# A change to a kernel

A Trainium2 kernel in raw Bass. Each change is traced through the code before it is run; then its result is given, and at the end why.

## The inputs

From the reference program:

~~~python
kernel_name = 'mk_vit_tower_cls_d2_tok_img1024_r4_d69e80'
~~~

The reference program's inputs, by name, type and shape:

~~~text
x: float32 [8, 512, 256, 4]
cls_tok: float32 [1, 1, 256]
L0_tok_weight: float32 [256, 4]
L0_tok_weighted_sum: float32 [256, 256]
L0_attn_sf_w: float32 [256, 256]
L0_attn_sf_b: float32 [256]
L0_attn_mask: float32 [256, 256]
L0_attn_wq: float32 [256, 256]
L0_attn_bq: float32 [256]
L0_attn_wk: float32 [256, 256]
L0_attn_bk: float32 [256]
L0_attn_wv: float32 [256, 256]
L0_attn_bv: float32 [256]
L0_attn_wo: float32 [256, 256]
L0_attn_bo: float32 [256]
L0_attn_ff1_w: float32 [1024, 256]
L0_attn_ff1_b: float32 [1024]
L0_attn_ff2_w: float32 [256, 1024]
L0_attn_ff2_b: float32 [256]
L0_attn_g1: float32 [256]
L0_attn_b1: float32 [256]
L0_attn_g2: float32 [256]
L0_attn_b2: float32 [256]
L0_attn_g3: float32 [256]
L0_attn_b3: float32 [256]
L0_ffn_w_gate: float32 [704, 256]
L0_ffn_w_up: float32 [704, 256]
L0_ffn_w_down: float32 [256, 704]
L1_attn_w_in: float32 [1024, 256]
L1_attn_b_in: float32 [1024]
L1_attn_w_conv: float32 [512, 1, 4]
L1_attn_b_conv: float32 [512]
L1_attn_w_xproj: float32 [32, 512]
L1_attn_w_dt: float32 [16, 512]
L1_attn_b_dt: float32 [16]
L1_attn_w_out: float32 [256, 512]
L1_ffn_W_qkv: float32 [256, 768]
L1_ffn_b_qkv: float32 [768]
L1_ffn_W_gate: float32 [256, 8]
L1_ffn_b_gate: float32 [8]
L1_ffn_W_experts: float32 [8, 256, 256]
L1_ffn_b_experts: float32 [8, 256]
~~~

## The kernel

This version passes the check below. Parts that the changes do not touch are left out, as marked.

~~~python
import concourse.bass as bass
from concourse import mybir
from contextlib import ExitStack
import numpy as np
FP32 = mybir.dt.float32
BF16 = mybir.dt.bfloat16
U32 = mybir.dt.uint32
ALU = mybir.AluOpType
ACT = mybir.ActivationFunctionType
AX = mybir.AxisListType.X
P = 128
B, S, D, DP1 = 8, 512, 256, 4
KD = D // P
# ... lines 14 to 16 left out
BLK = 16
DI, DS, DC = 2 * D, 16, 4
E = 8
TB = S // P
NT = 1 + B * TB
TOK = NT * P
EPS = 1e-5
COLS, _at = {}, 0
for _name, _n in (("g1", 2), ("b1", 2), ("g2", 2), ("b2", 2), ("g3", 2), ("b3", 2), ("bq", 2), ("bk", 2),
                  ("ff1_b", 8), ("b_in", 4), ("b_conv", 4), ("w_conv", 16), ("bq1", 2), ("bk1", 2)):
    COLS[_name] = (_at, _n)
    _at += _n
NCOLS = _at
def tiles():
    for s in range(NT):
        yield s, s % 2, s // 2
# ... lines 33 to 43 left out
def past(eng, sem, value):
    if not isinstance(value, int) or value > 0:
        eng.wait_ge(sem, value)
class Chain:
    def __init__(self, eng, sem, base=0):
        self.eng, self.sem, self.base, self.n = eng, sem, base, 0
    def did(self, ins):
        ins.then_inc(self.sem, 1)
        self.n += 1
    def wait(self):
        self.eng.wait_ge(self.sem, self.base + self.n)
    def link(self, ins):
        self.did(ins)
        self.wait()
# ... lines 58 to 61 left out
    def sb(self, name, shape, dt=FP32):
        return self.ctx.enter_context(self.nc.sbuf_tensor(f"{self.name}_{name}", shape, dt))
    def sem(self, name):
        self.used.append(self.nc.alloc_semaphore(f"{self.name}_{name}"))
        return self.used[-1]
# ... lines 67 to 78 left out
def col(env, name, k=0):
    a, n = COLS[name]
    return env.cols[:, a + k:a + k + 1]
class Ahead:
    def __init__(self, region, sem):
        self.region, self.sem, self.at, self.loads = region, sem, 0, []
# ... lines 85 to 108 left out
        for dst, src in self.loads:
            sp.dma_start(dst, src).then_inc(self.sem, 16)
    def wait(self, eng):
        eng.wait_ge(self.sem, 16 * len(self.loads))
# ... lines 113 to 117 left out
        s_in = a.sem("in")
# ... lines 119 to 143 left out
    ps = env.ps
# ... lines 145 to 151 left out
        bias = a.sb("bias", [P, D])
# ... lines 153 to 155 left out
        zT = a.sb("zT", [P, 2, D])
        st = a.sb("st", [P, 6])
        mv = a.sb("mv", [P, 2, 2])
        rs = a.sb("rs", [P, 2, 2])
        t1 = a.sb("t1", [P, 4])
        s_w, s_fold, s_bias, s_wr, s_bc = (a.sem(n) for n in ("w", "fold", "bias", "wr", "bc"))
        s_xin = a.sems("xin", 4)
        s_tok0 = a.sem("tok0")
        s_tok, s_h, s_stat, s_rs, s_x0, s_x0b, s_z, s_T, s_zT, s_sf, s_x, c_dve, c_pool = (
            a.sem(n) for n in ("tok", "h", "stat", "rs", "x0", "x0b", "z", "T", "zT", "sf", "x", "c_dve", "c_pool"))
# ... lines 166 to 228 left out
            def take_zT(s, u):
                act.wait_ge(s_T, s + 1)
                if known(s) >= 2:
                    act.wait_ge(s_sf, s - 1)
                nc.scalar.copy(zT[:, u, :], ps[:, 2 + u, 0:D]).then_inc(s_zT, 1)
# ... lines 234 to 296 left out
        self.nc, self.env = nc, env
        self.st = a.sb("st", [P, 2, 6])
        self.mv = a.sb("mv", [P, 2, 2])
        self.rs = a.sb("rs", [P, 2])
        self.ve = a.sb("ve", [P, 2])
        self.z = a.sb("z", [P, 2, D])
        self.s_stat, self.s_rs, self.s_z, self.c_dve, self.c_pool = (
            a.sem(n) for n in ("stat", "rs", "z", "c_ln", "c_rs"))
    def on_pool(self, pool, s, u):
        nc, env = self.nc, self.env
        pool.wait_ge(self.s_stat, s + 1)
        if known(s) >= 2:
            pool.wait_ge(self.s_z, s - 1)
        nc.gpsimd.tensor_tensor(self.ve[:, u:u + 1], self.mv[:, u, 1:2], env.eps[:, :], ALU.add).then_inc(self.c_pool, 1)
        pool.wait_ge(self.c_pool, s + 1)
        nc.gpsimd.tensor_tensor(self.rs[:, u:u + 1], self.ve[:, u:u + 1], env.mhalf[:, :], ALU.pow).then_inc(self.s_rs, 1)
    def stats(self, dve, src, s, u):
        nc, env = self.nc, self.env
        nc.vector.bn_stats(self.st[:, u, :], src).then_inc(self.c_dve, 1)
        dve.wait_ge(self.c_dve, s + 1)
        nc.vector.memset(env.gap[0:1, :], 0.0)
        nc.vector.bn_aggr(self.mv[:, u, :], self.st[:, u, :]).then_inc(self.s_stat, 1)
    def apply(self, dve, src, s, u, s_T):
        dve.wait_ge(self.s_rs, s + 1)
        if known(s) >= 2:
            dve.wait_ge(s_T, s - 1)
        self.nc.vector.tensor_scalar(self.z[:, u, :], src, self.mv[:, u, 0:1], self.rs[:, u:u + 1],
                                     ALU.subtract, ALU.mult).then_inc(self.s_z, 1)
QK_W = 4 * P
SLOTS = 6
# ... lines 327 to 334 left out
def load_stacks(sp, io, m, b, qs, ks, sem, runs=RUNS):
    for at, n in runs:
        rows = slice(0, 2 * HD * n, 2) if at == 0 else slice(2 * HD * (at - 3) + 1, 2 * HD * (at - 3 + n), 2)
        for dst, slot in ((qs, 0), (ks, SLOTS - n)):
# ... lines 339 to 343 left out
    ps = env.ps
# ... lines 345 to 350 left out
        zT = a.sb("zT", [P, 2, D])
# ... lines 352 to 354 left out
        ln = Norm(nc, env, a)
        s_rep, s_pb, s_bias, s_fold, s_kbd = (a.sem(n) for n in ("rep", "pb", "bias", "fold", "kbd"))
        s_T, s_zT, s_qk, s_v, s_qkf, s_p0, s_rest, s_p1, s_p2, s_va, s_c, s_cls = (
            a.sem(n) for n in ("T", "zT", "qk", "v", "qkf", "p0", "rest", "p1", "p2", "va", "c", "cls"))
# ... lines 359 to 439 left out
            def project(s, u):
                pe.wait_ge(s_zT, s + 1)
                if known(s) >= 2:
                    pe.wait_ge(s_qkf, s - 1)
                for m in range(4):
                    for k in range(KD):
                        last = nc.tensor.matmul(ps[:, 2 + u, m * P:(m + 1) * P],
                                                wqk[m // 2][:, k, (m % 2) * P:(m % 2 + 1) * P],
                                                zT[:, u, k * P:(k + 1) * P], start=(k == 0), stop=(k == KD - 1))
                last.then_inc(s_qk, 1)
                if known(s) >= 2:
                    pe.wait_ge(s_va, s - 1)
                for k in range(KD):
                    last = nc.tensor.matmul(ps[:, 4 + u, 0:D], zT[:, u, k * P:(k + 1) * P], wv[:, k, :],
                                            start=(k == 0), stop=(k == KD - 1))
                last.then_inc(s_v, 1)
# ... lines 456 to 480 left out
            def take_zT(s, u):
                act.wait_ge(s_T, s + 1)
                if known(s) >= 2:
                    act.wait_ge(s_v, s - 1)
                nc.scalar.copy(zT[:, u, :], ps[:, u, 0:D]).then_inc(s_zT, 1)
# ... lines 486 to 620 left out
    def load_stacks(self, sp, io, b, runs=RUNS):
# ... lines 622 to 632 left out
        self.first = Half(self.area, 0, self.s_stacks[0], self.s_values[0])
# ... lines 634 to 654 left out
    ps = env.ps
# ... lines 656 to 670 left out
        s_pv, s_ctxs, s_t, s_o, c_dve = (a.sem(n) for n in ("pv", "ctxs", "t", "o", "c_dve"))
# ... lines 672 to 731 left out
            def turn(n):
                pe.wait_ge(s_ctxs, n + 1)
                past(pe, s_o, n)
                for t in range(TB):
                    last = nc.tensor.transpose(ps[:, 6, t * P:(t + 1) * P], ctx[:, n % 2, t * P:(t + 1) * P],
                                               env.ident[:, :])
                last.then_inc(s_t, 1)
# ... lines 739 to 832 left out
KI = 6
# ... lines 834 to 838 left out
        nb = val.shape[-1] // BLK
        self.ch, self.val, self.spacing = ch, val, spacing
# ... lines 841 to 845 left out
        q.ch.did(nc.vector.tensor_reduce(q.top, q.x_blocks, AX, ALU.max, apply_absolute_value=True))
# ... lines 847 to 867 left out
    for q, sem in zip(rows, done):
# ... lines 869 to 871 left out
class Rounder:
    def __init__(self, ch, x, val, spacing, gap, small):
        def blocks(v):
            return v.rearrange("p (n k) -> p n k", k=BLK)
        nb = val.shape[-1] // BLK
        self.ch, self.val, self.spacing, self.gap = ch, val, spacing, gap
# ... lines 878 to 883 left out
        q.ch.did(nc.vector.tensor_reduce(q.top, q.x_blocks, AX, ALU.max, apply_absolute_value=True))
# ... lines 885 to 893 left out
    for q, sem in zip(rows, masked):
# ... lines 895 to 897 left out
    for q, (sem, value) in zip(rows, gaps):
        dve.wait_ge(sem, value)
        q.ch.did(nc.vector.scalar_tensor_tensor(q.val, q.gap, MAGIC, q.val, ALU.add, ALU.add))
    for q, sem in zip(rows, done):
# ... lines 902 to 904 left out
def pass_mlp(nc, env, io):
    a = Area(nc, "mlp", owes=env.owed)
    ps = env.ps
    KF = FF // P
    T_O, T_Z, X2, FA, FB, F2 = range(6)
    with a.ctx:
# ... lines 911 to 914 left out
        zT = a.sb("zT", [P, D])
# ... lines 916 to 922 left out
        ln = Norm(nc, env, a)
        s_b1, s_b1c, s_g, s_os = (a.sem(n) for n in ("b1s", "b1c", "g", "os"))
        s_A, s_oT, s_xb, s_B, s_x2, s_C, s_zT, s_fa, s_fb, s_ra, s_rb, s_F2, s_hx, s_h, c_pool = (
# ... lines 926 to 931 left out
        def _(pe):
# ... lines 933 to 945 left out
            def project(s):
                pe.wait_ge(s_oT, s + 1)
                past(pe, s_x2, s)
                for k in range(KD):
                    last = nc.tensor.matmul(ps[:, X2, 0:D], oT[:, k * P:(k + 1) * P], wo[:, k, :],
                                            start=(k == 0), stop=(k == KD - 1))
                last.then_inc(s_B, 1)
# ... lines 953 to 1024 left out
        def _(dve):
# ... lines 1026 to 1039 left out
            def add_h(s):
                dve.wait_ge(s_F2, s + 1)
                dve.wait_ge(s_hx, s + 1)
                nc.vector.tensor_tensor(env.h[:, s, :], ps[:, F2, 0:D], env.h[:, s, :], ALU.add).then_inc(s_h, 1)
            def round_weights(n):
                if isinstance(n, int) and n == 0:
                    fp4.wait(dve)
# ... lines 1047 to 1052 left out
            for s, u, n in tiles():
# ... lines 1054 to 1056 left out
                dve.wait_ge(s_xb, s + 1)
# ... lines 1058 to 1067 left out
def pass_fp4(nc, env, io):
    a = Area(nc, "fp4", owed=env.owed)
    ps = env.ps
    GW = I4 // 2
    T_Z, G0, U0, T_H, DN = 0, 1, 3, 5, 7
    with a.ctx:
# ... lines 1074 to 1080 left out
        nm = a.sb("nm", [P, 2])
        nb = a.sb("nb", [P, 2])
        minus = a.sb("minus", [P, 2])
# ... lines 1084 to 1087 left out
        zq = a.sb("zq", [P, D])
        zT = a.sb("zT", [P, D])
        sg, hh, hgap, zgap = (env.o[:, n * KI:(n + 1) * KI, :].rearrange("p k d -> p (k d)")[:, 0:2 * f]
                              .rearrange("p (u f) -> p u f", u=2) for n, f in enumerate((I4, I4, I4, D)))
# ... lines 1092 to 1097 stand in the diff
                               "c_z", "c_h"))
        s_rs, s_z, s_zm, s_hm, s_zg, s_hg, c_rs, s_minus, s_free = (
            a.sem(n) for n in ("rsd", "zn", "zm", "hm", "zg", "hg", "c_rsd", "minus", "free"))
        block = a.block()
        @block.sync
        def _(sp):
            env.ahead["ssm"].start(sp)
# ... lines 1105 to 1109 left out
            for i in range(3):
                sp.dma_start(runs[:, i * n:(i + 1) * n, :], zero.to_broadcast([P, n, BLANK * D])).then_inc(env.s_blank_z, 16)
        @block.tensor
        def _(pe):
            for n in range(3):
                past(pe, s_wc, n - 1)
                for b in range(KI):
                    for k in range(KD):
                        src = pre.wn[n][:, b, k * P:(k + 1) * P] if n < 2 else pre.wn[n][:, k, b * P:(b + 1) * P]
# ... lines 1119 to 1122 left out
            def turn_z(s):
# ... lines 1124 to 1127 left out
                last.then_inc(s_T, 1)
            def gate_up(s, part):
                if part == 0:
                    pe.wait_ge(s_zT, s + 1)
# ... lines 1132 to 1163 left out
        def _(act):
            for n in range(3):
                act.wait_ge(s_wT, n + 1)
                for k in range(KD):
                    if n < 2:
                        dst = (wg, wu)[n][:, k, :].rearrange("p (b t) -> p b t", t=P)
                    else:
                        dst = wd[:, :, k * P:(k + 1) * P]
                    src = ps[:, 3 * (n % 2):3 * (n % 2) + 3, :].rearrange("p c (b k t) -> p (c b) k t", k=KD, t=P)[:, :, k, :]
                    last = nc.scalar.copy(dst, src)
                last.then_inc(s_wc, 1)
            def take_hT(s):
# ... lines 1176 to 1178 left out
                nc.scalar.copy(hT[:, 4:KI, :], ps[:, T_H + 1, 0:2 * P].rearrange("p (k t) -> p k t", t=P)).then_inc(s_hT, 1)
            def apply(s, u):
                act.wait_ge(s_rs, s + 1)
                past(act, s_zr, s - 1)
                nc.scalar.activation(z[:, u, :], env.h[:, s, :], ACT.Identity, bias=nb[:, u:u + 1],
                                     scale=ln.rs[:, u:u + 1]).then_inc(s_z, 1)
            def gaps_h(s, u):
                act.wait_ge(s_hm, s + 1)
                nc.scalar.activation(hgap[:, u, :], hsp[:, u, :], ACT.Relu, bias=minus[:, 0:1], scale=MAGIC).then_inc(s_hg, 1)
            def gaps_z(s, u):
                act.wait_ge(s_zm, s + 1)
                nc.scalar.activation(zgap[:, u, :], zsp[:, u, :], ACT.Relu, bias=minus[:, 0:1], scale=MAGIC).then_inc(s_zg, 1)
            def silu(s, u):
                past(act, s_hh, 2 * s - 2)
                for i in range(2):
                    act.wait_ge(s_gu, 4 * s + i + 1)
                    c = i * GW
                    nc.scalar.activation(sg[:, u, c:c + GW], ps[:, G0 + i, 0:GW], ACT.Silu).then_inc(s_sg, 1)
            act.wait_ge(s_minus, 1)
            apply(0, 0)
            for s, u, n in tiles():
# ... lines 1200 to 1202 left out
                if known(s) >= 1:
                    silu(s - 1, 1 - u)
                if known(s) < NT - 1:
                    apply(s + 1, 1 - u)
                act.wait_ge(s_T, s + 1)
                past(act, s_gu, 4 * s)
# ... lines 1209 to 1214 stand in the diff
                take_hT(s)
        @block.gpsimd
        def _(pool):
            def blocks(v):
                return v.rearrange("p (n k) -> p n k", k=BLK)
            def statistics(s, u):
                pool.wait_ge(ln.s_stat, s + 1)
                past(pool, s_z, s - 1)
                pool.wait_ge(s_minus, 1)
                nc.gpsimd.tensor_tensor(ln.ve[:, u:u + 1], ln.mv[:, u, 1:2], env.eps[:, :], ALU.add)
                nc.gpsimd.tensor_tensor(nm[:, u:u + 1], ln.mv[:, u, 0:1], minus[:, 1:2], ALU.mult).then_inc(c_rs, 1)
                pool.wait_ge(c_rs, 2 * s + 1)
                nc.gpsimd.tensor_tensor(ln.rs[:, u:u + 1], ln.ve[:, u:u + 1], env.mhalf[:, :], ALU.pow).then_inc(c_rs, 1)
                pool.wait_ge(c_rs, 2 * s + 2)
                nc.gpsimd.tensor_tensor(nb[:, u:u + 1], nm[:, u:u + 1], ln.rs[:, u:u + 1], ALU.mult).then_inc(s_rs, 1)
            def scale(s, u, rounded, val, small, free, out, done):
                pool.wait_ge(rounded, s + 1)
                past(pool, free, s)
                nb = val.shape[-1] // BLK
                nc.gpsimd.tensor_tensor(blocks(out), blocks(val[:, u, :]),
                                        small[:, u, 1, :].rearrange("p (n a) -> p n a", a=1).to_broadcast([P, nb, BLK]),
                                        ALU.mult).then_inc(done, 1)
            def scale_z(s, u):
# ... lines 1238 to 1247 stand in the diff
            for s in range(NT - 3, NT):
                scale_h(s, s % 2)
        @block.vector
        def _(dve):
            nc.vector.memset(env.x[:, 0:BLANK, :], 0.0).then_inc(s_blank, 1)
            nc.vector.memset(hq[:, I4:IP], 0.0)
            nc.vector.memset(minus[:, 0:1], -MAGIC)
            nc.vector.memset(minus[:, 1:2], -1.0).then_inc(s_minus, 1)
            def row_z(s, u):
                dve.wait_ge(s_z, s + 1)
# ... lines 1258 to 1270 left out
            def add_h(s):
                dve.wait_ge(s_dn, s + 1)
                nc.vector.tensor_tensor(env.h[:, s, :], ps[:, DN, 0:D], env.h[:, s, :], ALU.add).then_inc(s_h, 1)
            ln.stats(dve, env.h[:, 0, :], 0, 0)
            for s, u, n in tiles():
                if known(s) < NT - 1:
                    if known(s) >= 1:
                        dve.wait_ge(s_rs, s)
                    ln.stats(dve, env.h[:, s + 1, :], s + 1, 1 - u)
# ... lines 1280 to 1282 left out
                normalize_blocks(nc, qs, masked)
                if known(s) >= 2:
                    product(s - 2, u)
# ... lines 1286 to 1291 stand in the diff
                if s < NT - 1:
                    product(s + 1, (s + 1) % 2)
                snap_blocks(dve, nc, row, ((s_hg, s + 1),), (s_hr,))
                add_h(s - 1)
            add_h(NT - 1)
# ... lines 1297 to 1513 stand in the diff
ROUTE = E + E + NT + E * E + NSLOT
GC = E + 2 * NH
BLANK = 5
# ... lines 1517 to 1523 left out
def pass_experts(nc, env, io):
    a = Area(nc, "moe", owed=env.owed)
    ps = env.ps
    T_Z, V, CN, GT = 0, 2, 3, 5
# ... lines 1528 to 1534 left out
    with a.ctx:
# ... lines 1536 to 1553 left out
        zT = a.sb("zT", [P, 4, D])
# ... lines 1555 to 1573 left out
        after = room.rearrange("p a t -> p (a t)")[0:1, 0:2 * NSLOT * E].rearrange("p (n j e) -> p n j e", n=2, e=E)
# ... lines 1575 to 1586 left out
        st = a.sb("st", [P, 2, 2, 6])
        mv = a.sb("mv", [P, 2, 2, 2])
        rs = a.sb("rs", [P, 2, 2])
        ve = a.sb("ve", [P, 2, 2])
        nm = a.sb("nm", [P, 2, 2])
        no = a.sb("no", [P, 1])
        warm = a.sb("warm", [P, 1])
        bias_4 = a.sb("bias_4", [P, 4])
        s_u, s_e, s_l, s_m, s_a, s_ys, s_y0, s_h0, s_mm, s_h, c_dve = (
            a.sem(n) for n in ("u", "e", "l", "m", "a", "ysc", "y0s", "h0", "mm", "h", "c_dve"))
        s_fold, s_kq, s_kq0, s_in, s_wT, s_wTs, s_M, s_wg, s_bc, s_q0 = (
            a.sem(n) for n in ("fold", "kqs", "kq0", "in", "wTp", "wTs", "M", "wgs", "bcs", "q0"))
        s_stat, s_rs, s_z, c_ln, c_rs = (a.sem(n) for n in ("stat", "rss", "zs_", "c_ln", "c_rs"))
        s_T, s_zT, s_g, s_mx, s_ex, s_qk, s_v, s_p0, s_rest, s_p1, s_p2, s_va = (
            a.sem(n) for n in ("T", "zTs", "gs", "mx", "exs", "qk", "vs", "p0", "rests", "p1", "p2", "va"))
# ... lines 1602 to 1672 left out
        def _(pe):
# ... lines 1674 to 1698 left out
            def gate(s):
                pe.wait_ge(s_zT, s + 1)
                past(pe, s_chosen, s)
                past(pe, s_place, s - 1)
                if s == 1:
                    pe.wait_ge(s_wg, KD)
                    pe.wait_ge(s_bc, 1)
                b, width = (0, E) if s == 0 else ((s - 1) // TB, GC)
                for k in range(KD):
                    last = nc.tensor.matmul(ps[:, GT, 0:width], zT[:, s % 4, k * P:(k + 1) * P], wgc[:, k, b, 0:width],
                                            start=(k == 0), stop=(k == KD - 1), skip_group_check=True)
                last.then_inc(s_g, 1)
# ... lines 1711 to 1752 left out
            def totals(s):
                for j in range(2):
                    last = nc.tensor.matmul(ps[:, CN, 0:E], tri[:, 1, :], chosen[:, s % 3, j, :], start=False, stop=False,
                                            skip_group_check=True)
# ... lines 1757 to 1797 left out
            def turn(j):
                pe.wait_ge(s_zs[j % NY], 16 * (j // NY + 1))
                past(pe, s_dz, j - 1)
                for k in range(KD):
                    last = nc.tensor.transpose(ps[:, D_T[j % 2], k * P:(k + 1) * P], zs[j % NY][:, k * P:(k + 1) * P],
                                               env.ident[:, :])
                last.then_inc(s_dT, 1)
# ... lines 1805 to 1854 left out
            def take_zT(s):
                act.wait_ge(s_T, s + 1)
                past(act, s_qk, s - 4)
                past(act, s_v, s - 3)
                nc.scalar.copy(zT[:, s % 4, :], ps[:, T_Z, 0:D]).then_inc(s_zT, 1)
# ... lines 1860 to 1994 left out
            def stats(p):
                u = (p + 1) % 2
                dve.wait_ge(*((s_h, p + 1) if p >= 0 else (s_h0, 1)))
                past(dve, s_rs, p)
                for i, s in enumerate(members(p)):
                    last = nc.vector.bn_stats(st[:, u, i, :], env.h[:, s, :])
                last.then_inc(c_ln, 1)
                dve.wait_ge(c_ln, p + 2)
                nc.vector.memset(env.gap[0:1, :], 0.0)
                for i, s in enumerate(members(p)):
                    last = nc.vector.bn_aggr(mv[:, u, i, :], st[:, u, i, :])
                last.then_inc(s_stat, 1)
# ... lines 2007 to 2144 left out
        rows = HD * SLOTS + 3
# ... lines 2146 to 2195 left out
    def turn(self, k):
        return (self.s - k) // 4 if self.i is None else self.i + (self.s - k) // 4
# ... lines 2198 to 2200 left out
def pass_attend(nc, env, io):
    a = Area(nc, "attend", owes=env.keep.used)
    ps = env.ps
    R = HD * SLOTS
    CR, KR, NR = 72, 96, 104
    SPLIT = slice(KR, NR + HALF)
    GROUPS = ((0, 3), (32, 2), (64, 1))
    RING = 3
    SC, MX, CTX, MISC = 0, RING, 2 * RING, 2 * RING + 1
# ... lines 2210 to 2360 left out
            def turn(group, parity, before, count):
                pe.wait_ge(s_ctxs, group + 1)
                past(pe, before, count)
                for t in range(TB):
                    last = nc.tensor.transpose(ps[:, MISC, t * P:(t + 1) * P], ctx[:, parity, t * P:(t + 1) * P],
                                               env.ident[:, :])
                last.then_inc(s_t, 1)
# ... lines 2368 to 2669 left out
        env = Lasting()
        env.keep, env.owed = keep, []
        env.h = keep.sb("h", [P, NT, D])
        env.x = keep.sb("x", [P, NT, D])
        env.o = keep.sb("o", [P, NT, D])
        env.ident = keep.sb("ident", [P, P])
        env.cols = keep.sb("cols", [P, NCOLS])
        env.ones = keep.sb("ones", [P, P])
        env.mhalf = keep.sb("mhalf", [P, 1])
        env.eps = keep.sb("eps", [P, 1])
        env.qk0 = keep.sb("qk0", [P, 4, B])
        env.kbd = keep.sb("kbd", [P, KD, NH])
        env.head_mask = keep.sb("head_mask", [P, KD, NH])
        env.gap = keep.sb("gap", [P, 1])
        env.ps = keep.ctx.enter_context(nc.psum_tensor("ps", [P, 8, 512], FP32))
        env.gap_pool = keep.sb("gap_pool", [P, 1])
        env.first_mx = keep.sb("first_mx", [P, 2, TB, HALF])
# ... lines 2687 to 2690 left out
        env.take_wait_dve, env.take_wait_pool = take_wait_dve, take_wait_pool
        env.early = [keep.sb("early0", [P, 6400]), keep.sb("early1", [P, 5400])]
        env.ahead = {}
# ... lines 2694 to 2704 left out
        w.w_in, w.w_pr, w.b_z = w.matrix(io["w_inT"]), w.matrix(io["w_prT"]), w.rows(io["b_z"])
# ... lines 2706 to 2718 left out
        env.pos = env.early[0][:, at:at + 2 * NT].bitcast(U32).rearrange("p (s j) -> p s j", j=2)
        env.gates = env.early[0][:, at + 2 * NT:at + 4 * NT].rearrange("p (s j) -> p s j", j=2)
        env.heads = Heads(env, keep)
        env.cs = env.early[1][:, env.heads.end:env.heads.end + (NT - 1) * GC].rearrange("p (n c) -> p n c", c=GC)
        env.s_blank, env.s_blank_z, env.s_last, env.s_late = (
            keep.sem(n) for n in ("blank", "blank_z", "last", "late"))
        env.planes = env.x.rearrange("p n d -> p (n d)")[:, BLANK * D:BLANK * D + 5 * SEQ].rearrange("p (n t) -> p n t", n=5)
# ... lines 2726 to 2735 left out
def kernel(**inputs):
# ... lines 2737 to 2742 left out
    def cols(v):
# ... lines 2744 to 2748 left out
    sent = {
# ... lines 2750 to 2757 left out
        "wqT": by_element(i["L0_attn_wq"].T),
        "wkT": by_element(i["L0_attn_wk"].T),
        "wvT": i["L0_attn_wv"].T,
        "bv": row("L0_attn_bv"),
        "woT": i["L0_attn_wo"].T,
        "bo": row("L0_attn_bo"),
        "ff1T": i["L0_attn_ff1_w"].T,
        "ff2T": i["L0_attn_ff2_w"].T,
        "ff2_b": row("L0_attn_ff2_b"),
# ... lines 2767 to 2775 stand in the diff
        "W_qkv": _np.concatenate([by_element(i["L1_ffn_W_qkv"][:, 0:D]), by_element(i["L1_ffn_W_qkv"][:, D:2 * D]),
                                  i["L1_ffn_W_qkv"][:, 2 * D:]], axis=1),
        "W_gate": i["L1_ffn_W_gate"],
# ... lines 2779 to 2781 left out
        "b_v1": i["L1_ffn_b_qkv"][2 * D:].reshape(1, -1),
        "route": _np.concatenate([CAP * _np.arange(E), _np.arange(E), P * _np.arange(NT),
                                  _np.tril(_np.ones((E, E))).reshape(-1), _np.arange(NSLOT)]).reshape(1, -1).astype(_np.float32),
# ... lines 2785 to 2796 left out
    arrays, io = {}, {}
# ... lines 2798 to 2800 left out
        io[name] = nc.dram_tensor(f"in_{name}", a.shape, _mybir.dt.from_np(a.dtype), kind="ExternalInput").ap()
# ... lines 2802 to 2806 left out
def scratch(nc, io):
    io["qk_parts"] = nc.dram_tensor("qk_parts", (2, SLOTS, P, NT, P), BF16, kind="Internal").ap()
    io["v_all"] = nc.dram_tensor("v_all", (NT, P, NH * (HD + 1)), FP32, kind="Internal").ap()
    io["ssm"] = nc.dram_tensor("ssm", (5, B * DS, 1), FP32, kind="Internal").ap()
# ... lines 2811 to 2815 left out
~~~

## The check

Each version is built for the chip and then run in the instruction-level simulator with its race detector on. The run must end, and the outputs must be finite and agree with the reference within bounds. A version can fail by a data race, a semaphore race, a deadlock, NaN or inf, wrong values, a read of memory that it has not written, or a refusal by the build. The simulator fills memory that was never written with NaN and refuses most reads of bytes that still belong to an earlier tile. The race detector takes semaphore waits and drains, with what follows from them, as order. Queue order serves between TensorE's matmuls and transposes, except in the row-tile case below; on another engine it does not order a compute instruction's write after an earlier compute instruction's read, whatever the distance. It also counts as data races, when nothing orders them, two engines on one PSUM bank and 32-partition quadrant, reads included; two matmuls from different row tiles of one tiling mode into one bank and quadrant; and two Pool instructions in which different Q7 cores both read or both write the same 16 partitions, the cores being counted from each operand's start partition. A wait on an engine's compute instruction covers its earlier compute instructions. Most reads of SBUF or PSUM bytes last written under another tensor's name are refused, padding included.

## Change 1, to the kernel above

~~~diff
--- before.py
+++ after.py
@@ -1092,6 +1092,11 @@
         hq = a.sb("hq", [P, IP])
         hT = a.sb("hT", [P, KI, P])
         ln = Norm(nc, env, a)
+        first = env.o[:, 4 * KI:4 * KI + FIRST, :]
+        f_st = a.sb("f_st", [P, FIRST, 6])
+        f_mv = a.sb("f_mv", [P, FIRST, 2])
+        f_rs, f_ve, f_nb = (a.sb(n, [P, FIRST]) for n in ("f_rs", "f_ve", "f_nb"))
+        s_fbn, s_fstat, s_frs, c_first = (a.sem(n) for n in ("fbn", "fstat", "frs", "c_first"))
         s_wT, s_wc, s_blank = (a.sem(n) for n in ("wT", "wc", "blank"))
         s_zq, s_T, s_zT, s_gu, s_sg, s_hh, s_hq, s_TH, s_hT, s_dn, s_h, s_zr, s_hr, c_z, c_h = (
             a.sem(n) for n in ("zq", "T", "zTs", "gu", "sgs", "hhs", "hqs", "TH", "hTs", "dn", "hs", "zr", "hr",
@@ -1209,6 +1214,12 @@
                 nc.scalar.copy(zT[:, :], ps[:, T_Z, 0:D]).then_inc(s_zT, 1)
                 if known(s) >= 3:
                     take_hT(s - 3)
+                if 0 <= s - FIRST_AT - FIRST - 2 < FIRST:
+                    i = s - FIRST_AT - FIRST - 2
+                    if i == 0:
+                        act.wait_ge(s_frs, 1)
+                    nc.scalar.activation(first[:, i, :], env.h[:, i, :], ACT.Identity, bias=f_nb[:, i:i + 1],
+                                         scale=f_rs[:, i:i + 1])
             silu(NT - 1, (NT - 1) % 2)
             for s in range(NT - 3, NT):
                 gaps_h(s, s % 2)
@@ -1238,10 +1249,19 @@
                 scale(s, u, s_zr, zv, z_small, s_T, zq[:, :], s_zq)
             def scale_h(s, u):
                 scale(s, u, s_hr, hv, h_small, s_TH, hq[:, 0:I4], s_hq)
+            def first_statistics():
+                ch = Chain(pool, c_first)
+                pool.wait_ge(s_fstat, 1)
+                ch.did(nc.gpsimd.tensor_tensor(f_ve[:, :], f_mv[:, :, 1], env.eps[:, :].to_broadcast([P, FIRST]), ALU.add))
+                ch.link(nc.gpsimd.tensor_tensor(f_nb[:, :], f_mv[:, :, 0], minus[:, 1:2].to_broadcast([P, FIRST]), ALU.mult))
+                ch.link(nc.gpsimd.tensor_tensor(f_rs[:, :], f_ve[:, :], env.mhalf[:, :].to_broadcast([P, FIRST]), ALU.pow))
+                nc.gpsimd.tensor_tensor(f_nb[:, :], f_nb[:, :], f_rs[:, :], ALU.mult).then_inc(s_frs, 1)
             statistics(0, 0)
             for s, u, n in tiles():
                 if known(s) < NT - 1:
                     statistics(s + 1, 1 - u)
+                if s == FIRST_AT + FIRST + 1:
+                    first_statistics()
                 scale_z(s, u)
                 if known(s) >= 3:
                     scale_h(s - 3, 1 - u)
@@ -1286,6 +1306,15 @@
                 snap_blocks(dve, nc, qs, gaps, done)
                 if known(s) >= 4:
                     add_h(s - 4)
+                if 0 <= s - FIRST_AT < FIRST:
+                    dve.wait_ge(s_h, s - FIRST_AT + 1)
+                    nc.vector.bn_stats(f_st[:, s - FIRST_AT, :], env.h[:, s - FIRST_AT, :]).then_inc(s_fbn, 1)
+                if s == FIRST_AT + FIRST:
+                    dve.wait_ge(s_fbn, FIRST)
+                    nc.vector.memset(env.gap[0:1, :], 0.0)
+                    for i in range(FIRST):
+                        last = nc.vector.bn_aggr(f_mv[:, i, :], f_st[:, i, :])
+                    last.then_inc(s_fstat, 1)
             for s in range(NT - 3, NT):
                 row = (row_h(s, s % 2),)
                 normalize_blocks(nc, row, (s_hm,))
@@ -1297,217 +1326,283 @@
 MI = DI // P
 SEQ = 1 + S
 A_IN, B_IN, DT_IN, X_IN, Z_IN = range(5)
+FIRST, FIRST_AT = 1 + TB, 12
+ZW, PW = 2 * DS, 4 * DS
 def pass_ssm_in(nc, env, io):
     a = Area(nc, "ssm", owes=env.owed)
     ps = env.ps
     X0, Z16, T0, PR = 0, 4, 5, 7
     H = DC - 1
+    ZT, PT = P // ZW, P // PW
+    GT = MI * B
+    LAG = 2
     with a.ctx:
         pre = env.ahead["ssm"]
         w_in, w_pr, b_z = pre.w_in, pre.w_pr, pre.b_z
-        zT = a.sb("zT", [P, KD, S])
+        first = env.o[:, 4 * KI:4 * KI + FIRST, :]
+        zT0 = a.sb("zT0", [P, KD, B])
+        zT = a.sb("zT", [P, 2, KD, S])
         xb = a.sb("xb", [P, MI, H + S])
         cv = a.sb("cv", [P, MI, S])
+        xs0 = a.sb("xs0", [P, MI, B])
         xs = a.sb("xs", [P, MI, S])
-        z16 = a.sb("z16", [DS, S])
-        pr = a.sb("pr", [3 * DS, S])
-        ln = Norm(nc, env, a)
-        s_xb, s_T, s_zT, s_in, s_zin, s_z16, s_cv, s_xs, s_pr, s_prs, c_dve = (
-            a.sem(n) for n in ("xb", "T", "zTs", "in", "zin", "z16s", "cvs", "xss", "prs", "prc", "c_dve"))
-        s_oz, s_op, s_ox, s_o0, s_xb0 = (a.sem(n) for n in ("oz", "op", "ox", "o0", "xb0"))
+        z0 = a.sb("z0", [ZW, B])
+        z16 = a.sb("z16", [P, P])
+        pr0 = a.sb("pr0", [PW, B])
+        pr = a.sb("pr", [P, S // PT])
+        b_tap = a.sb("b_tap", [P, MI])
+        b_cls = a.sb("b_cls", [P, MI])
+        warm = a.sb("warm", [P, 1])
+        st = a.sb("st", [P, 2, 6])
+        mv = a.sb("mv", [P, 3, 2])
+        rs, ve, nm, nb = (a.sb(n, [P, 3]) for n in ("rs", "ve", "nm", "nb"))
+        minus = a.sb("minus", [P, 1])
+        z = a.sb("z", [P, 3, D])
+        s_bias, s_bn, s_stat, c_rs, s_rs, s_z, s_T, s_zT = (
+            a.sem(n) for n in ("bias", "bn", "stat", "c_rs", "rs", "z", "T", "zTs"))
+        s_in, s_zin, s_xb, s_tap, s_z16, s_cv, s_xs, s_st, s_prs, c_dve = (
+            a.sem(n) for n in ("in", "zin", "xb", "tap", "z16s", "cvs", "xss", "sts", "prc", "c_dve"))
+        s_oz, s_op, s_ox, s_o0 = (a.sem(n) for n in ("oz", "op", "ox", "o0"))
         block = a.block()
-        def width(b):
-            return B if isinstance(b, int) and b == -1 else S
+        def token(x, c):
+            return x.rearrange("n (b a) -> n b a", a=1), io["ssm"][c].rearrange("(b n) t -> n b t", n=DS)
         @block.sync
         def _(sp):
             env.ahead["moe"].start(sp)
+            def first_token():
+                sp.wait_ge(s_z16, 1)
+                src, dst = token(z0[0:DS, :], Z_IN)
+                sp.dma_start(dst, src, allow_slow_non_contiguous=True).then_inc(s_o0, 16)
+                sp.wait_ge(s_xs, MI)
+                src, dst = token(xs0[0:DS, 0, :], X_IN)
+                sp.dma_start(dst, src, allow_slow_non_contiguous=True).then_inc(s_o0, 16)
+                sp.wait_ge(s_prs, 1)
+                for c in range(3):
+                    src, dst = token(pr0[DS * c:DS * (c + 1), :], c)
+                    sp.dma_start(dst, src, allow_slow_non_contiguous=True).then_inc(s_o0, 16)
             def batch(b):
-                n = b + 2
-                w = width(b)
-                if isinstance(b, int) and b == -1:
-                    def time(c):
-                        return io["ssm"][c].rearrange("(b n) t -> n b t", n=DS)
-                    sp.wait_ge(s_z16, 1)
-                    sp.dma_start(time(Z_IN), z16[:, 0:w].rearrange("n (b a) -> n b a", a=1), allow_slow_non_contiguous=True).then_inc(s_oz, 16)
-                    sp.wait_ge(s_xs, MI)
-                    sp.dma_start(time(X_IN), xs[0:DS, 0, 0:w].rearrange("n (b a) -> n b a", a=1), allow_slow_non_contiguous=True).then_inc(s_ox, 16)
-                    sp.wait_ge(s_prs, 1)
+                rows = slice(b * DS, (b + 1) * DS)
+                sp.wait_ge(s_z16, b + 2)
+                for j in range(ZT):
+                    sp.dma_start(env.planes[rows, Z_IN, 1 + P * j:1 + P * (j + 1)], z16[ZW * j:ZW * j + DS, :]).then_inc(s_oz, 16)
+                sp.wait_ge(s_xs, MI * (b + 1) + 1)
+                sp.dma_start(env.planes[rows, X_IN, 1:SEQ], xs[0:DS, 0, :]).then_inc(s_ox, 16)
+                sp.wait_ge(s_prs, b + 2)
+                n = S // PT
+                for j in range(PT):
                     for c in range(3):
-                        sp.dma_start(time(c), pr[DS * c:DS * (c + 1), 0:w].rearrange("n (b a) -> n b a", a=1),
-                                     allow_slow_non_contiguous=True)\
-                            .then_inc(s_o0, 16)
-                    return
-                rows = slice(b * DS, (b + 1) * DS)
-                sp.wait_ge(s_z16, n)
-                sp.dma_start(env.planes[rows, Z_IN, 1:SEQ], z16[:, :]).then_inc(s_oz, 16)
-                sp.wait_ge(s_xs, MI * n)
-                sp.dma_start(env.planes[rows, X_IN, 1:SEQ], xs[0:DS, 0, :]).then_inc(s_ox, 16)
-                sp.wait_ge(s_prs, n)
-                for c in range(3):
-                    sp.dma_start(env.planes[rows, c, 1:SEQ], pr[DS * c:DS * (c + 1), :]).then_inc(s_op, 16)
-            batch(-1)
-            sp.wait_ge(s_o0, 48)
-            sp.wait_ge(s_oz, 16)
-            sp.wait_ge(s_ox, 16)
+                        sp.dma_start(env.planes[rows, c, 1 + n * j:1 + n * (j + 1)],
+                                     pr[PW * j + DS * c:PW * j + DS * (c + 1), :]).then_inc(s_op, 16)
+            first_token()
+            batch(0)
+            sp.wait_ge(s_o0, 80)
             sp.dma_start(env.planes[:, :, 0:1], io["ssm"].rearrange("c r t -> r c t"), allow_slow_non_contiguous=True).then_inc(s_o0, 16)
-            for b in range(B):
+            for b in range(1, B):
                 batch(b)
-            sp.wait_ge(s_o0, 64)
-            sp.wait_ge(s_oz, 16 * (B + 1))
-            sp.wait_ge(s_ox, 16 * (B + 1))
-            sp.wait_ge(s_op, 48 * B)
+            sp.wait_ge(s_o0, 96)
+            sp.wait_ge(s_oz, 16 * ZT * B)
+            sp.wait_ge(s_ox, 16 * B)
+            sp.wait_ge(s_op, 48 * PT * B)
         @block.tensor
         def _(pe):
             pre.wait(pe)
-            def turn(b):
-                w = width(b)
-                for t in range(1 if w == B else TB):
-                    s = 0 if w == B else 1 + TB * b + t
-                    bank = T0 if w == B else T0 + (1 + t) % 2
-                    pe.wait_ge(ln.s_z, s + 1)
-                    past(pe, s_zT, s - 1)
-                    for k in range(KD):
-                        last = nc.tensor.transpose(ps[:, bank, k * P:(k + 1) * P],
-                                                   ln.z[:, 0 if w == B else (1 + t) % 2, k * P:(k + 1) * P], env.ident[:, :])
-                    last.then_inc(s_T, 1)
-            def project(b):
-                n = b + 1
-                w = width(b)
-                pe.wait_ge(s_zT, 1 if w == B else 1 + TB * (b + 1))
-                for m in range(MI):
-                    past(pe, s_xb, MI * (n - 1) + m + 1)
-                    for k in range(KD):
-                        last = nc.tensor.matmul(ps[:, X0 + m, 0:w], w_in[:, k, m * P:(m + 1) * P], zT[:, k, 0:w],
-                                                start=(k == 0), stop=(k == KD - 1))
-                    last.then_inc(s_in, 1)
-                past(pe, s_z16, n)
+            def turn(s):
+                if s >= FIRST:
+                    pe.wait_ge(s_z, s - FIRST + 1)
+                past(pe, s_zT, s - 1)
+                src = first[:, s, :] if s < FIRST else z[:, s % 3, :]
                 for k in range(KD):
-                    last = nc.tensor.matmul(ps[0:DS, Z16, 0:w], w_in[:, k, DI:DI + DS], zT[:, k, 0:w],
+                    last = nc.tensor.transpose(ps[:, T0 + s % 2, k * P:(k + 1) * P], src[:, k * P:(k + 1) * P], env.ident[:, :])
+                last.then_inc(s_T, 1)
+            def first_project(m):
+                if m == 0:
+                    pe.wait_ge(s_zT, 1)
+                for k in range(KD):
+                    last = nc.tensor.matmul(ps[:, X0 + m, 0:B], w_in[:, k, m * P:(m + 1) * P], zT0[:, k, :],
+                                            start=(k == 0), stop=(k == KD - 1))
+                last.then_inc(s_in, 1)
+            def first_gate():
+                for k in range(KD):
+                    last = nc.tensor.matmul(ps[0:ZW, Z16, 0:B], w_in[:, k, DI:DI + ZW], zT0[:, k, :],
                                             start=(k == 0), stop=(k == KD - 1))
                 last.then_inc(s_zin, 1)
-            def states(b):
-                n = b + 1
-                w = width(b)
-                past(pe, s_prs, n)
+            def first_states():
+                pe.wait_ge(s_xs, MI)
                 for m in range(MI):
-                    pe.wait_ge(s_xs, MI * n + m + 1)
-                    last = nc.tensor.matmul(ps[0:3 * DS, PR, 0:w], w_pr[:, m, :], xs[:, m, 0:w],
-                                            start=(m == 0), stop=(m == MI - 1))
-                last.then_inc(s_pr, 1)
-            turn(-1)
-            project(-1)
-            states(-1)
+                    last = nc.tensor.matmul(ps[0:PW, PR, 0:B], w_pr[:, m, :], xs0[:, m, :], start=(m == 0), stop=(m == MI - 1))
+                last.then_inc(s_st, MI)
+            def project(g):
+                b, m = g // MI, g % MI
+                if m == 0:
+                    pe.wait_ge(s_zT, 1 + TB * (b + 1))
+                pe.wait_ge(*((s_xs, m + 1) if b == 0 else (s_tap, g - MI + 1)))
+                for k in range(KD):
+                    last = nc.tensor.matmul(ps[:, X0 + m, :], w_in[:, k, m * P:(m + 1) * P], zT[:, b % 2, k, :],
+                                            start=(k == 0), stop=(k == KD - 1))
+                last.then_inc(s_in, 1)
+            def gate(b):
+                pe.wait_ge(s_z16, b + 1)
+                for k in range(KD):
+                    for j in range(ZT):
+                        last = nc.tensor.matmul(ps[ZW * j:ZW * (j + 1), Z16, 0:P], w_in[:, k, DI:DI + ZW],
+                                                zT[:, b % 2, k, P * j:P * (j + 1)], start=(k == 0), stop=(k == KD - 1),
+                                                skip_group_check=True, tile_position=(0, ZW * j))
+                last.then_inc(s_zin, 1)
+            def states(g):
+                b, m = g // MI, g % MI
+                if m == 0:
+                    pe.wait_ge(s_prs, b + 1)
+                pe.wait_ge(s_xs, MI + g + 1)
+                n = S // PT
+                for j in range(PT):
+                    last = nc.tensor.matmul(ps[PW * j:PW * (j + 1), PR, 0:n], w_pr[:, m, :], xs[:, m, n * j:n * (j + 1)],
+                                            start=(m == 0), stop=(m == MI - 1), skip_group_check=True, tile_position=(0, PW * j))
+                last.then_inc(s_st, 1)
             turn(0)
-            project(0)
-            with pe.Fori(1, B) as b:
-                turn(b)
-                project(b)
-                states(b - 1)
-            states(B - 1)
+            turn(1)
+            for m in range(MI):
+                first_project(m)
+                if m + 2 < FIRST:
+                    turn(m + 2)
+            first_gate()
+            for g in range(GT):
+                if g == 1:
+                    first_states()
+                project(g)
+                if g == 0:
+                    turn(FIRST)
+                if g + 6 < NT:
+                    turn(g + 6)
+                if g % MI == 1:
+                    gate(g // MI)
+                if g >= LAG:
+                    states(g - LAG)
+            for g in range(GT - LAG, GT):
+                states(g)
         @block.scalar
         def _(act):
             pre.wait(act)
-            def take_zT(b):
-                n = b + 1
-                w = width(b)
-                for t in range(1 if w == B else TB):
-                    s = 0 if w == B else 1 + TB * b + t
-                    bank = T0 if w == B else T0 + (1 + t) % 2
-                    act.wait_ge(s_T, s + 1)
-                    if t == 0:
-                        past(act, s_zin, n)
-                    nc.scalar.copy(zT[:, :, t * P:(t + 1) * P], ps[:, bank, 0:D].rearrange("p (k t) -> p k t", k=KD))\
-                        .then_inc(s_zT, 1)
-            def take_in(b):
-                n = b + 1
-                w = width(b)
-                for m in range(MI):
-                    act.wait_ge(s_in, MI * n + m + 1)
-                    past(act, s_cv, MI * (n - 1) + m + 1)
-                    nc.scalar.activation(xb[:, m, H:H + w], ps[:, X0 + m, 0:w], ACT.Identity,
-                                         bias=col(env, "b_in", m)).then_inc(s_xb, 1)
-                act.wait_ge(s_zin, n + 1)
-                past(act, s_oz, 16 * n)
-                nc.scalar.activation(z16[:, 0:w], ps[0:DS, Z16, 0:w], ACT.Identity, bias=b_z[:, :]).then_inc(s_z16, 1)
-            def silu(b):
-                n = b + 1
-                w = width(b)
-                for m in range(MI):
-                    act.wait_ge(s_cv, MI * n + m + 1)
-                    if m == 0:
-                        past(act, s_pr, n)
-                        past(act, s_ox, 16 * n)
-                    nc.scalar.activation(xs[:, m, 0:w], cv[:, m, 0:w], ACT.Silu, bias=col(env, "b_conv", m)).then_inc(s_xs, 1)
-            def states(b):
-                n = b + 1
-                w = width(b)
-                act.wait_ge(s_pr, n + 1)
-                past(act, s_op, 48 * (n - 1))
-                nc.scalar.copy(pr[:, 0:w], ps[0:3 * DS, PR, 0:w]).then_inc(s_prs, 1)
-            take_zT(-1)
-            take_in(-1)
-            silu(-1)
-            states(-1)
-            act.wait_ge(s_o0, 48)
-            act.wait_ge(s_xb0, 1)
+            def take_zT(s):
+                act.wait_ge(s_T, s + 1)
+                b, t = (s - 1) // TB, (s - 1) % TB
+                if b >= 2:
+                    act.wait_ge(s_in, MI * (b - 1) + MI)
+                    act.wait_ge(s_zin, b)
+                dst, n = (zT0[:, :, :], B) if s == 0 else (zT[:, b % 2, :, t * P:(t + 1) * P], P)
+                nc.scalar.copy(dst, ps[:, T0 + s % 2, 0:D].rearrange("p (k t) -> p k t", k=KD)[:, :, 0:n]).then_inc(s_zT, 1)
+            def apply(s):
+                n = s - FIRST
+                act.wait_ge(s_rs, n + 1)
+                past(act, s_T, s - 2)
+                nc.scalar.activation(z[:, s % 3, :], env.h[:, s, :], ACT.Identity, bias=nb[:, s % 3:s % 3 + 1],
+                                     scale=rs[:, s % 3:s % 3 + 1]).then_inc(s_z, 1)
+            def last_tap(m):
+                return col(env, "w_conv", DC * m + DC - 1)
+            def first_in(m):
+                act.wait_ge(s_in, m + 1)
+                nc.scalar.activation(xb[:, m, H - 1:H], ps[:, X0 + m, 0:1], ACT.Identity, bias=col(env, "b_in", m)).then_inc(s_xb, 1)
+                if m == 0:
+                    act.wait_ge(s_bias, 2)
+                nc.scalar.activation(xs0[:, m, :], ps[:, X0 + m, 0:B], ACT.Silu, bias=b_cls[:, m:m + 1], scale=last_tap(m))\
+                    .then_inc(s_xs, 1)
+            def take_in(g):
+                m = g % MI
+                act.wait_ge(s_in, MI + g + 1)
+                past(act, s_cv, g - MI + 1)
+                nc.scalar.activation(xb[:, m, H:H + S], ps[:, X0 + m, :], ACT.Identity, bias=col(env, "b_in", m)).then_inc(s_xb, 1)
+                past(act, s_xs, MI + g - MI + 1 if g >= MI else 0)
+                nc.scalar.activation(cv[:, m, :], ps[:, X0 + m, :], ACT.Identity, bias=b_tap[:, m:m + 1], scale=last_tap(m))\
+                    .then_inc(s_tap, 1)
+            def take_gate(b):
+                act.wait_ge(s_zin, b + 2)
+                past(act, s_oz, 16 * ZT * b)
+                nc.scalar.activation(z16[:, :], ps[:, Z16, 0:P], ACT.Identity, bias=b_z).then_inc(s_z16, 1)
+            def silu(g):
+                b, m = g // MI, g % MI
+                act.wait_ge(s_cv, g + 1)
+                past(act, s_st, MI + g - MI + 1 if g >= MI else 0)
+                if m == 0:
+                    past(act, s_ox, 16 * b)
+                nc.scalar.activation(xs[:, m, :], cv[:, m, :], ACT.Silu, bias=col(env, "b_conv", m)).then_inc(s_xs, 1)
+            def take_states(b):
+                act.wait_ge(s_st, MI * (b + 2))
+                past(act, s_op, 48 * PT * b)
+                nc.scalar.copy(pr[:, :], ps[:, PR, 0:S // PT]).then_inc(s_prs, 1)
             take_zT(0)
-            take_in(0)
-            with act.Fori(1, B) as b:
-                take_zT(b)
-                silu(b - 1)
-                take_in(b)
-                states(b - 1)
-            silu(B - 1)
-            states(B - 1)
+            take_zT(1)
+            take_zT(2)
+            for m in range(MI):
+                first_in(m)
+                if m + 3 < FIRST:
+                    take_zT(m + 3)
+            act.wait_ge(s_zin, 1)
+            nc.scalar.activation(z0[:, :], ps[0:ZW, Z16, 0:B], ACT.Identity, bias=b_z[0:ZW, :]).then_inc(s_z16, 1)
+            apply(FIRST)
+            apply(FIRST + 1)
+            for g in range(GT + LAG):
+                if g >= LAG:
+                    silu(g - LAG)
+                if g >= LAG + MI and (g - LAG) % MI == 0:
+                    take_states((g - LAG) // MI - 1)
+                if g < GT:
+                    if FIRST <= g + 5 < NT:
+                        take_zT(g + 5)
+                    if FIRST + 2 <= g + 7 < NT:
+                        apply(g + 7)
+                    take_in(g)
+                if g == 1:
+                    act.wait_ge(s_st, MI)
+                    nc.scalar.copy(pr0[:, :], ps[0:PW, PR, 0:B]).then_inc(s_prs, 1)
+                if g % MI == 2 and g < GT:
+                    take_gate(g // MI)
+            nc.scalar.activation(warm[:, :], env.eps[:, :], ACT.Exp)
+            take_states(B - 1)
         @block.gpsimd
         def _(pool):
-            for s, u, n in tiles():
-                ln.on_pool(pool, s, u)
+            for s in range(FIRST, NT):
+                n, u = s - FIRST, s % 3
+                ch = Chain(pool, c_rs, 2 * n)
+                pool.wait_ge(s_stat, n + 1)
+                past(pool, s_z, n - 2)
+                nc.gpsimd.tensor_tensor(ve[:, u:u + 1], mv[:, u, 1:2], env.eps[:, :], ALU.add)
+                ch.link(nc.gpsimd.tensor_tensor(nm[:, u:u + 1], mv[:, u, 0:1], minus[:, :], ALU.mult))
+                ch.link(nc.gpsimd.tensor_tensor(rs[:, u:u + 1], ve[:, u:u + 1], env.mhalf[:, :], ALU.pow))
+                nc.gpsimd.tensor_tensor(nb[:, u:u + 1], nm[:, u:u + 1], rs[:, u:u + 1], ALU.mult).then_inc(s_rs, 1)
         @block.vector
         def _(dve):
-            def norm(b):
-                if isinstance(b, int) and b == -1:
-                    ln.stats(dve, env.h[:, 0, :], 0, 0)
-                    ln.apply(dve, env.h[:, 0, :], 0, 0, s_T)
-                    return
-                for t in range(TB + 1):
-                    s = 1 + TB * b + t
-                    if t < TB:
-                        ln.stats(dve, env.h[:, s, :], s, (1 + t) % 2)
-                    if t:
-                        ln.apply(dve, env.h[:, s - 1, :], s - 1, t % 2, s_T)
-            def convolve(b):
-                n = b + 1
-                w = width(b)
-                for m in range(MI):
-                    ch = Chain(dve, c_dve, 4 + (DC - 1) * (MI * (n - 1) + m)) if w == S else None
-                    dve.wait_ge(s_xb, MI * n + m + 1)
-                    past(dve, s_xs, MI * (n - 1) + m + 1)
-                    wc = [col(env, "w_conv", DC * m + j) for j in range(DC)]
-                    if w == B:
-                        nc.vector.tensor_scalar(cv[:, m, 0:w], xb[:, m, H:H + w], wc[DC - 1], None, ALU.mult).then_inc(s_cv, 1)
-                        continue
-                    ch.link(nc.vector.tensor_scalar(cv[:, m, :], xb[:, m, 0:S], wc[0], None, ALU.mult))
-                    for j in range(1, DC):
-                        ins = nc.vector.scalar_tensor_tensor(cv[:, m, :], xb[:, m, j:j + S], wc[j], cv[:, m, :],
-                                                             ALU.mult, ALU.add)
-                        if j < DC - 1:
-                            ch.link(ins)
-                        else:
-                            ins.then_inc(s_cv, 1)
+            def stats(s):
+                n = s - FIRST
+                nc.vector.bn_stats(st[:, s % 2, :], env.h[:, s, :]).then_inc(s_bn, 1)
+                dve.wait_ge(s_bn, n + 1)
+                past(dve, s_rs, n - 2)
+                nc.vector.memset(env.gap[0:1, :], 0.0)
+                nc.vector.bn_aggr(mv[:, s % 3, :], st[:, s % 2, :]).then_inc(s_stat, 1)
+            def convolve(g):
+                m = g % MI
+                ch = Chain(dve, c_dve, (DC - 2) * g)
+                dve.wait_ge(s_tap, g + 1)
+                if g < MI:
+                    dve.wait_ge(s_xb, MI + g + 1)
+                for j in range(DC - 1):
+                    ins = nc.vector.scalar_tensor_tensor(cv[:, m, :], xb[:, m, j:j + S], col(env, "w_conv", DC * m + j), cv[:, m, :],
+                                                         ALU.mult, ALU.add)
+                    if j < DC - 2:
+                        ch.link(ins)
+                    else:
+                        ins.then_inc(s_cv, 1)
+            taps = env.cols[:, COLS["w_conv"][0]:COLS["w_conv"][0] + MI * DC].rearrange("p (m j) -> p m j", j=DC)
+            b_in, b_conv = (env.cols[:, COLS[n][0]:COLS[n][0] + MI] for n in ("b_in", "b_conv"))
             nc.vector.memset(xb[:, :, 0:H - 1], 0.0)
-            norm(-1)
-            convolve(-1)
-            ch = Chain(dve, c_dve)
-            for m in range(MI):
-                ch.did(nc.vector.tensor_copy(xb[:, m, H - 1:H], xb[:, m, H:H + 1]))
-            ch.wait()
-            dve.sem_inc(s_xb0, 1)
-            norm(0)
-            with dve.Fori(1, B) as b:
-                norm(b)
-                convolve(b - 1)
-            convolve(B - 1)
+            nc.vector.memset(minus[:, :], -1.0)
+            nc.vector.tensor_tensor(b_tap[:, :], b_in, taps[:, :, DC - 1], ALU.mult).then_inc(s_bias, 1)
+            dve.wait_ge(s_bias, 1)
+            nc.vector.tensor_tensor(b_cls[:, :], b_tap[:, :], b_conv, ALU.add).then_inc(s_bias, 1)
+            for s in range(FIRST, FIRST + 3):
+                stats(s)
+            for g in range(GT):
+                convolve(g)
+                if g + FIRST + 3 < NT:
+                    stats(g + FIRST + 3)
 CAP = (NT + 1) * P
 NSLOT = 2 * NT + E - 1
 ROWS = E * CAP + NSLOT * P
@@ -2767,9 +2862,9 @@
         "w_gate": _np.pad(i["L0_ffn_w_gate"], ((0, IP - I4), (0, 0))),
         "w_up": _np.pad(i["L0_ffn_w_up"], ((0, IP - I4), (0, 0))),
         "w_down": _np.pad(i["L0_ffn_w_down"], ((0, 0), (0, IP - I4))),
-        "w_inT": i["L1_attn_w_in"][:DI + DS].T,
-        "b_z": i["L1_attn_b_in"][DI:DI + DS].reshape(DS, 1),
-        "w_prT": _np.concatenate([i["L1_attn_w_xproj"], i["L1_attn_w_dt"]]).T,
+        "w_inT": i["L1_attn_w_in"][:DI + ZW].T,
+        "b_z": _np.tile(i["L1_attn_b_in"][DI:DI + ZW], P // ZW).reshape(P, 1),
+        "w_prT": _np.pad(_np.concatenate([i["L1_attn_w_xproj"], i["L1_attn_w_dt"]]), ((0, PW - 3 * DS), (0, 0))).T,
         "b_dt": _np.tile(i["L1_attn_b_dt"], B).reshape(P, 1),
         "w_outT": _np.tile(i["L1_attn_w_out"][:, :DS].T, (B, 1)),
         "group": _np.kron(_np.eye(B, dtype=_np.float32), _np.ones((DS, 1), _np.float32)),
~~~

### Trace

1. Hunks in order.
 - fp4 setup: `first` = env.o slots 24..28, tiles f_st, f_mv, f_rs, f_ve, f_nb, and four semaphores.
 - fp4 ACT: `first[:, i]` is written at s = 19..23.
 - fp4 Pool: `first_statistics` runs at s = 18.
 - fp4 DVE: bn_stats at s = 12..16, bn_aggr at 17.
 - pass_ssm_in: rewritten with three z slots, two zT slots, banks 0-3 (X0), 4, 5/6, 7, and new counts.
 - Host: w_inT has 544 columns, b_z 128 rows, w_prT 64 columns.

2. fp4 DVE. NT = 33, FIRST = 5. At s = 12, `dve.wait_ge(s_h, 1)` comes after `add_h(8)` is issued, so nine increments are due. At s = 16 it asks for 5 and 13 are due. `s_fbn` reaches 5, and `dve.wait_ge(s_fbn, FIRST)` orders f_st before bn_aggr.

3. fp4 Pool at s = 18. Could it stall the ring? `statistics(19)` stands before it and already needs DVE iteration 18, which follows the `s_fstat` increment of iteration 17. Chain: did plus link gives 2 and waits 2; pow gives 3 and waits 3; f_nb is then rewritten in place. Every operand starts at partition 0, so each core stays on its own partitions. `minus` was waited for in `statistics`.

4. fp4 ACT. `act.wait_ge(s_frs, 1)` at s = 19 brings f_rs, f_nb and, through s_fstat and s_h, env.h[0..4]. Does `first` overlap sg, hh, hgap or zgap? They take `env.o[:, n*KI:(n+1)*KI]` for n = 0..3, slots 0..23; `first` begins at 24. Later ACT instructions signal, so these five writes are covered before the block ends. The regions of the ahead loads are in lines left out.

5. ssm DVE start. The memset of xb 0:2 and `minus` precede the b_tap instruction that raises s_bias, and the wait on 1 covers them. b_cls raises it to 2. ACT waits for 2 before its first use of b_cls. b_tap = b_in*w3, b_cls = b_tap + b_conv, so `xs0` = silu(w3*x + w3*b_in + b_conv), the earlier result for the first token. xb column 2 takes x of column 0, as the removed tensor_copy did.

6. Prologue of PE against ACT.
 - PE: turn 0, turn 1, fp(0) on s_zT 1, turn 2 on s_zT 1, fp(1), turn 3 on 2, fp(2), turn 4 on 3, fp(3), first_gate.
 - ACT: take 0, 1, 2, first_in 0, take 3, first_in 1, take 4, first_in 2, 3, then z0.
 - take 2 needs turn 2, which needs only take 0. take 4 needs turn 4, which needs take 2. No cycle. s_zT ends at 5.

7. PE g = 0: project(0) waits s_zT 5 and s_xs 1. turn(5) needs s_z 1 and turn(6) needs s_z 2, both from apply(5) and apply(6) before the ACT loop. ACT g = 0: take 5, apply 7 (s_rs 3, stats 5..7 issued at the start), take_in(0) on s_in 5. PE g = 1: first_states on s_xs 4, then project(1), turn 7 on s_zT 6, gate(0) on s_z16 1. ACT g = 1 waits s_st 4 for pr0 after take_in(1).
 PE g = 2: states(0) waits s_prs 1 and s_xs 5; the latter is silu(0) at ACT g = 2, fed by convolve(0) on s_tap 1.

8. Middle, g = 6. PE project(6) waits s_tap 3; turn(12) waits s_zT 11 (take 10, ACT g = 5) and s_z 8 (apply 12, ACT g = 5); states(4) waits s_xs 9 and s_prs 2. ACT g = 6 runs silu(4), then take_states(0) on s_st 8 = 4 + states 0..3, the last issued at PE g = 5. apply(g+7) needs stats after convolve(g-1), hence take_in(g-1), already past.

9. Last trips. turn(32) at g = 26, take 32 at ACT 27, project(28) on s_zT 33. Final take_states(7) waits 36 = 4 + 32. SP totals: s_o0 80 then 96, s_oz 64 per batch, s_op 96 per batch, s_ox 16; all match. Intermediate waits such as 64*b occur before the next batch's DMAs may be issued, so no later DMA can fill them.

10. Reuse of buffers.
 - zT slot for b = 2: waits s_in 8 and s_zin 2, meaning project(3) and gate(0) are complete.
 - xb: s_cv g-3.
 - cv: s_xs g+1 = silu(g-4) complete.
 - xs: s_st g+1 = states(g-4) complete.
 - z: s_T s-2 = turn(s-3) complete.
 - rs/nb: s_z n-2. mv: s_rs n-2.
 - st (two slots): bn_aggr(s-2) precedes bn_stats(s-1), whose s_bn wait comes before bn_stats(s).

11. PSUM. X0 banks: project waits s_xs m+1 and later s_tap, ACT's last read of the bank. Banks 5/6: s_zT s-1. Bank 4: s_z16. Bank 7: s_prs. Do the interleaved groups in bank 4 clear one another? The Trainium skill's PSUM page limits the clear to bank × quadrants written; the four outputs sit at partitions 0, 32, 64, 96. In bank 7 the halves are quadrants 0-1 and 2-3. All use row tile 0, and matmuls complete in order, so one increment on the last is enough.

12. Values and shapes. z16[32j:32j+16, 0:128] goes to columns 1+128j; pr rows 64j+16c go to columns 1+256j; the b_z tiling repeats every 32 rows, in line. Convolution: cv starts as w3*x, with taps 0..2 added, and chain base 2g matches two links per group.

13. `last.then_inc(s_st, MI)` adds 4 from a matmul. The Trainium skill's overview gives 1 for compute semaphores, in a short list of constraints. No printed compute `then_inc` of the kernel adds more than 1, so whether the builder takes it stays open; arithmetically the counts agree. The loaders `w.rows` and `w.matrix` and their room are left out, with growth of about 100 elements.

14. Weighing. No ordering, count or value fault was found. The riskiest new access is ACT's take_zT rewriting a zT half, closed by `act.wait_ge(s_in, MI * (b - 1) + MI)` and `act.wait_ge(s_zin, b)`. What remains is the increment of 4 and the unseen loader regions. The forecast is that the version will pass.

Verdict before the run: it passes the check (chance of passing: 82 in 100).

### Result

The version passed the check. It also gave the right result on a Trainium2 chip.

## Why change 1 passed

A near version failed with a data race:

~~~text
PsumBankConflict: PSUM bank conflict (core 0): Activation READ(ps) and the earlier PE WRITE(ps) both use PSUM bank 6, partitions 0-31, and nothing orders them: the earlier instruction is PE instruction #3842 and engine Activation is only synchronized with PE instructions through #3840.
Prior Instruction I-15205 :  PE Matmult out=[dt.float32@ps_set+3200:[[4096, 128], [1, 128]]] in=[dt.float32@keep_ident_set:[[128, 128], [1, 128]], dt.float32@ssm_z_set+640:[[768, 128], [1, 128]]] start_tensor_calc=True stop_tensor_calc=True is_transpose=True tile_size=(128, 128) tile_position=(0, 0)  update:S[ssm_T]++1
[cut]
~~~

From that version to this one:

~~~diff
--- before.py
+++ after.py
@@ -1470,8 +1470,8 @@
                     first_states()
                 project(g)
-                if FIRST <= g + 6 < NT:
-                    turn(g + 6)
                 if g == 0:
                     turn(FIRST)
+                if g + 6 < NT:
+                    turn(g + 6)
                 if g % MI == 1:
                     gate(g // MI)
~~~

The fragile place is the counted semaphore `s_T`. Each `turn(s)` adds 1, and `take_zT(s)` waits for `s_T` to reach `s + 1`, so the count identifies tile s only while PE issues the turns in ascending s. At g = 0 two turns fall together. The lines `if g == 0: turn(FIRST)`, followed by `if g + 6 < NT: turn(g + 6)`, issue turn(5) and then turn(6).

The near version issued turn(6) first. That raised `s_T` to 6, which is exactly the value `take_zT(5)` waits for, so ACT could read `ps[:, T0 + s % 2, ...]`, bank 6, while turn(5) was still writing it.

The message fits. Its output offset 3200 is 6*512 + 128, the k = 1 transpose into bank 6. Its source `ssm_z` + 640 is slot 5 % 3 = 2 at column 128. ACT was ordered only through #3840, likely the last transpose of turn(6), and not through #3842, the k = 1 transpose of turn(5).

The deciding rule, that a wait covers only instructions up to the one whose increment meets it, comes from the check's text and the message. The Trainium skill's PSUM page adds that an engine reading a bank and quadrant during a TensorE write raises a collision and mostly gets wrong data. The near version on a chip: not run.

The trace in hindsight. The forecast was right. Step 7 decided it most nearly: it lists turn(5) before turn(6) at g = 0 and take 5 on ACT. Yet neither it nor step 11 says that `act.wait_ge(s_T, s + 1)` names the right transpose only through that order; step 11 closes banks 5 and 6 from the writer's side with `s_zT` alone. Step 10's z reuse on `s_T` leans on the same unstated order. The riskiest access chosen in step 14 was the overwrite of `zT`, not the read of the PSUM bank. Step 13 rested on left-out loaders and an open question about `last.then_inc(s_st, MI)`; the pass settles both for this kernel, in the check and on the chip.

To carry over. When a software pipeline signals tiles through one counting semaphore, list the producer's issue order through the prologue and first trips, and confirm that the k-th increment comes from the tile the k-th wait reads. Check this for the reader as well as for buffer reuse.
